# Vector-engine schedule of the edge pipeline: accumulate lag, position of the one-hot build, and its drain-time wait

A Trainium2 kernel in raw Bass, reviewed for correctness before it was run.

## The reference

~~~python
import numpy as np
import jax
import jax.numpy as jnp
def _softmax(x, axis=-1):
    return jax.nn.softmax(x, axis=axis)
def _gelu(x):
    return jax.nn.gelu(x, approximate=True)
def _silu(x):
    return jax.nn.silu(x)
def _sigmoid(x):
    return jax.nn.sigmoid(x)
def _layernorm(x, axis=-1, eps=1e-05):
    m = jnp.mean(x, axis=axis, keepdims=True)
    v = jnp.var(x, axis=axis, keepdims=True)
    return (x - m) / jnp.sqrt(v + eps)
def _scatter_add(tgt, idx, src, axis=0):
    return tgt.at[idx].add(src)
def _segment_sum(src, seg, n):
    return jax.ops.segment_sum(src, seg, n)
kernel_name = 'mk_gnn_resnorm_d1_gnn_r8_3ff2d0'
def setup_inputs(seed: int=0):
    np.random.seed(seed)
    _w = jnp.asarray
    def _rec_inputs():
        import jax
        import jax.numpy as jnp
        _gk = jax.random.key(seed)
        x = -0.0003713 + 1 * jax.random.normal(jax.random.fold_in(_gk, 1), (6250, 128), jnp.float32)
        _s = jax.random.randint(jax.random.fold_in(_gk, 2), (50000,), 0, 6250, jnp.int32)
        _d = jax.random.randint(jax.random.fold_in(_gk, 3), (50000,), 0, 6250, jnp.int32)
        _loop = jnp.arange(6250, dtype=jnp.int32)
        src = jnp.concatenate([_s, _d, _loop])
        dst = jnp.concatenate([_d, _s, _loop])
        _o = jnp.argsort(dst, stable=True)
        src = src[_o]
        dst = dst[_o]
        edge_attr_5 = 0.000254407 + 0.99978 * jax.random.normal(jax.random.fold_in(_gk, 11), (106250, 5), jnp.float32)
        return (x, src, dst, edge_attr_5)
    x, src, dst, edge_attr_5 = _rec_inputs()
    def _L0_gnn_setup():
        import jax, jax.numpy as jnp
        import numpy as np
        N_NODES = 12500
        N_EDGES = 200000
        D_IN = 128
        D_MSG = 128
        D_HID = 128
        D_EDGE = 5
        D_CAT = D_IN + D_MSG
        D_U1, D_U2, D_OUT = (214, 172, 128)
        def _leaky(x):
            return jax.nn.leaky_relu(x, negative_slope=0.01)
        key = jax.random.key(seed)
        ks = jax.random.split(key, 12)
        def kaiming(k, shape):
            fan_in = shape[1]
            gain = np.sqrt(2.0 / (1.0 + 0.01 ** 2))
            return jax.random.normal(k, shape, dtype=jnp.float32) * (gain / np.sqrt(fan_in))
        x = jax.random.normal(ks[0], (N_NODES, D_IN), dtype=jnp.float32)
        edge_index = jax.random.randint(ks[1], (2, N_EDGES), 0, N_NODES, dtype=jnp.int64)
        edge_attr = jax.random.normal(ks[2], (N_EDGES, D_EDGE), dtype=jnp.float32)
        return {'x': x, 'edge_index': edge_index, 'edge_attr': edge_attr, 'Wm1': kaiming(ks[3], (D_HID, D_EDGE)), 'bm1': jnp.zeros((D_HID,), jnp.float32), 'Wm2': kaiming(ks[4], (D_HID, D_HID)), 'bm2': jnp.zeros((D_HID,), jnp.float32), 'Wm3': kaiming(ks[5], (D_MSG, D_HID)), 'bm3': jnp.zeros((D_MSG,), jnp.float32), 'ln_g': jnp.ones((D_CAT,), jnp.float32), 'ln_b': jnp.zeros((D_CAT,), jnp.float32), 'Wu1': kaiming(ks[6], (D_U1, D_CAT)), 'bu1': jnp.zeros((D_U1,), jnp.float32), 'Wu2': kaiming(ks[7], (D_U2, D_U1)), 'bu2': jnp.zeros((D_U2,), jnp.float32), 'Wu3': kaiming(ks[8], (D_OUT, D_U2)), 'bu3': jnp.zeros((D_OUT,), jnp.float32)}
    _L0_gnn_all = _L0_gnn_setup()
    _L0_gnn_in = {k: v for k, v in _L0_gnn_all.items() if k in ('Wm1', 'bm1', 'Wm2', 'bm2', 'Wm3', 'bm3', 'ln_g', 'ln_b', 'Wu1', 'bu1', 'Wu2', 'bu2', 'Wu3', 'bu3')}
    del _L0_gnn_all
    return {'x': x, 'src': src, 'dst': dst, 'edge_attr_5': edge_attr_5, 'L0_gnn_Wm1': _L0_gnn_in['Wm1'], 'L0_gnn_bm1': _L0_gnn_in['bm1'], 'L0_gnn_Wm2': _L0_gnn_in['Wm2'], 'L0_gnn_bm2': _L0_gnn_in['bm2'], 'L0_gnn_Wm3': _L0_gnn_in['Wm3'], 'L0_gnn_bm3': _L0_gnn_in['bm3'], 'L0_gnn_ln_g': _L0_gnn_in['ln_g'], 'L0_gnn_ln_b': _L0_gnn_in['ln_b'], 'L0_gnn_Wu1': _L0_gnn_in['Wu1'], 'L0_gnn_bu1': _L0_gnn_in['bu1'], 'L0_gnn_Wu2': _L0_gnn_in['Wu2'], 'L0_gnn_bu2': _L0_gnn_in['bu2'], 'L0_gnn_Wu3': _L0_gnn_in['Wu3'], 'L0_gnn_bu3': _L0_gnn_in['bu3']}
def reference(x, src, dst, edge_attr_5, L0_gnn_Wm1, L0_gnn_bm1, L0_gnn_Wm2, L0_gnn_bm2, L0_gnn_Wm3, L0_gnn_bm3, L0_gnn_ln_g, L0_gnn_ln_b, L0_gnn_Wu1, L0_gnn_bu1, L0_gnn_Wu2, L0_gnn_bu2, L0_gnn_Wu3, L0_gnn_bu3):
    import jax
    import jax.numpy as jnp
    def _L0_gnn_ref(x, edge_index, edge_attr, Wm1, bm1, Wm2, bm2, Wm3, bm3, ln_g, ln_b, Wu1, bu1, Wu2, bu2, Wu3, bu3):
        import jax, jax.numpy as jnp
        import numpy as np
        N_NODES = 12500
        N_EDGES = 200000
        D_IN = 128
        D_MSG = 128
        D_HID = 128
        D_EDGE = 5
        D_CAT = D_IN + D_MSG
        D_U1, D_U2, D_OUT = (214, 172, 128)
        def _leaky(x):
            return jax.nn.leaky_relu(x, negative_slope=0.01)
        h = _leaky(edge_attr @ Wm1.T + bm1)
        h = _leaky(h @ Wm2.T + bm2)
        msg = h @ Wm3.T + bm3
        dst = edge_index[1]
        aggr = jax.ops.segment_sum(msg, dst, num_segments=x.shape[0])
        cat = jnp.concatenate([x, aggr], axis=-1)
        mu = jnp.mean(cat, axis=-1, keepdims=True)
        var = jnp.mean((cat - mu) ** 2, axis=-1, keepdims=True)
        nrm = (cat - mu) * jax.lax.rsqrt(var + 1e-05) * ln_g + ln_b
        u = _leaky(nrm @ Wu1.T + bu1)
        u = _leaky(u @ Wu2.T + bu2)
        return u @ Wu3.T + bu3
    edge_index = jnp.stack([src, dst])
    x = _layernorm(x + _L0_gnn_ref(x, edge_index, edge_attr_5, L0_gnn_Wm1, L0_gnn_bm1, L0_gnn_Wm2, L0_gnn_bm2, L0_gnn_Wm3, L0_gnn_bm3, L0_gnn_ln_g, L0_gnn_ln_b, L0_gnn_Wu1, L0_gnn_bu1, L0_gnn_Wu2, L0_gnn_bu2, L0_gnn_Wu3, L0_gnn_bu3), axis=-1)
    return x
_drawn_inputs = setup_inputs
def setup_inputs(seed=0):
    import zlib
    import numpy as np
    out = dict(_drawn_inputs(seed))
    spreads = {'L0_gnn_bm1': (0.0, 0.1),
     'L0_gnn_bm2': (0.0, 0.1),
     'L0_gnn_bm3': (0.0, 0.1),
     'L0_gnn_ln_g': (1.0, 0.2),
     'L0_gnn_ln_b': (0.0, 0.1),
     'L0_gnn_bu1': (0.0, 0.1),
     'L0_gnn_bu2': (0.0, 0.1),
     'L0_gnn_bu3': (0.0, 0.1)}
    factors = {}
    for name, (base, spread) in spreads.items():
        noise = np.random.default_rng([zlib.crc32(name.encode()), seed]).standard_normal(out[name].shape)
        drawn = base * np.exp(spread * noise) if base else spread * noise
        out[name] = jnp.asarray(drawn.astype(out[name].dtype))
    for name, factor in factors.items():
        out[name] = (out[name] * factor).astype(out[name].dtype)
    return out
~~~

## The kernel before

This version passed the check below.

Parts that the change does not touch are left out, as marked.

~~~python
import concourse.bass as bass
from concourse import mybir
from contextlib import ExitStack
import numpy as np
F32 = mybir.dt.float32
F32R = mybir.dt.float32r
BF16 = mybir.dt.bfloat16
I32 = mybir.dt.int32
ALU = mybir.AluOpType
ACT = mybir.ActivationFunctionType
AX = mybir.AxisListType
NODES, EDGES, D, DE = 6250, 106250, 128, 5
U1, U2 = 214, 172
P = 128
GT = 4
GE = GT * P
PIECE = 8192
PIECES = -(-EDGES // PIECE)
EPAD = PIECES * PIECE
GROUPS = EPAD // GE
TILES = EPAD // P
R = DE + 1
K54 = 9 * R
PC = R * PIECE // P
CHUNK = 2048
CG = CHUNK // GE
BODY = 2 * CG
TURNS = GROUPS // BODY
PG = PIECE // GE
W = D + 1
WH = D + 2
WL = WH + D
WIN = 64
NT = -(-NODES // P)
LASTROWS = NODES - (NT - 1) * P
ST = 4
SUPERS = -(-NT // ST)
H1, H2 = U1 // 2, U2 // 2
NB = 7
SLOPE = 0.01
EPS = 1e-5
def gnn_kernel(nc, ea, dst_t, dst_g, x, wm1, wm1t, bm1, wm2t, bm2, wm3t, bm3, ln_g, ln_b,
               wu1t, bu1, wu2t, bu2, wu3t, bu3, out):
    ctx = ExitStack()
    with ctx:
        def sb(name, shape, dt=F32):
            return ctx.enter_context(nc.sbuf_tensor(name, shape, dt))
        def sem(name):
            return ctx.enter_context(nc.semaphore(name))
        parts_dram = nc.dram_tensor("parts_dram", [PIECES, K54, PIECE], BF16)
        wparts_dram = nc.dram_tensor("wparts_dram", [3 * R, 2 * D], BF16)
        meta_dram = nc.dram_tensor("meta_dram", [3, GROUPS], I32)
        ps = ctx.enter_context(nc.psum_tensor("ps", [P, 8, 512], F32))
# ... lines 54 to 77 left out
        ea_part = sb("ea_part", [P, 3, PC], BF16)
        gmin = sb("gmin", [GROUPS // 2, 2], I32)
        gmax = sb("gmax", [GROUPS // 2, 2], I32)
        gpar = sb("gpar", [GROUPS // 2, 2], I32)
        ghalf = sb("ghalf", [GROUPS // 2, 2], I32)
        gmeta = sb("gmeta", [GROUPS // 2, 3, 2], I32)
        base_b = sb("base_b", [P, GROUPS], I32)
        meta_row = sb("meta_row", [1, 2 * GROUPS], I32)
        span_max = sb("span_max", [1, 1], I32)
        flag = sb("flag", [1, 1], I32)
# ... lines 88 to 115 left out
        o_sb = sb("o_sb", [P, 2, ST, D])
        gdst = shift[0:GROUPS // 2, :, :].rearrange("p a b -> p (a b)")[:, 0:2 * GE].bitcast(I32)\
            .rearrange("p (a e) -> p a e", a=2)
        node_iota = shift[:, :, :].rearrange("p a b -> p (a b)")[:, 0:NT * P]
# ... lines 120 to 151 left out
        onehot_ready = sem("onehot_ready")
        s3_done = sem("s3_done")
        acc_done = sem("acc_done")
        g_tile_in = sem("g_tile_in")
# ... lines 156 to 195 left out
        N_WEIGHTS, N_LATE = 5, 14
# ... lines 197 to 211 left out
        def _(sp):
# ... lines 213 to 251 left out
            with sp.If(general < 1):
# ... lines 253 to 257 left out
                def feed(q, first, store, load):
                    sp.wait_ge(parts_out, 48 * (q + 1))
                    load_chunk(q, 0, not first)
                    load_chunk(q, 1, not first)
                    load_chunk(q, 2, True)
                    if store:
# ... lines 264 to 307 left out
        def _(act):
# ... lines 309 to 323 left out
            with act.If(general < 1):
# ... lines 325 to 331 left out
                def high_part(g, j):
                    act.wait_ge(h2_ready, g + 1)
                    act.activation(h2_parts[:, j % 4, :, 0:D], h2[:, j % 4, :].rearrange("p (t f) -> p t f", t=GT),
                                   ACT.Copy).then_inc(hi_ready, 1)
                def act_edge_step(s, j, peeled, last=False):
                    if not peeled:
                        for value in (s - 1, s - 2, s + 1):
                            act.compute_val(value)
                    if not (peeled and s < 2) and not (last and s - 2 >= GROUPS):
                        second_relu(s - 2, (j - 2) % BODY)
                    if not (peeled and s < 3):
                        high_part(s - 3, (j - 3) % BODY)
                    if not last:
                        first_relu(s, j)
                for j in range(BODY):
                    act_edge_step(j, j, True)
                with act.Fori(1, TURNS) as i:
                    for j in range(BODY):
                        act_edge_step(i * BODY + j, j, False)
                for j in range(3):
                    act_edge_step(GROUPS + j, j, True, True)
            with act.Else():
                with act.Fori(0, TILES) as t:
# ... lines 355 to 368 left out
                n = tiles_of(s, 0, static) * P
                if static is None or static >= 1:
                    act.wait_ge(u1_done, 2 * s)
                for h in range(2):
                    act.wait_ge(t_done, 2 * s + h + 1)
                    act.activation(nrmT[:, h, 0:n], ps[:, 1 + h, 0:n], ACT.Identity,
                                   bias=lnb[:, h:h + 1], scale=lng[:, h:h + 1]).then_inc(nrmT_ready, 1)
            def add_bias(s, static, done, read, z, bank, bias, rows, ready):
                n = tiles_of(s, 0, static) * P
                for h in range(2):
                    act.wait_ge(done, 2 * s + h + 1)
                    if static is None or static >= 1:
                        act.wait_ge(read, 2 * s + h - 1)
                    act.activation(z[:, h, 0:n], ps[0:rows, bank + h, 0:n], ACT.Identity, bias=bias[:, h:h + 1])\
                        .then_inc(ready, 1)
            def normalise(s, q, par, static, half_):
                nt = tiles_of(s, q, static)
                t0 = from_tile(s, q)
                b = (par + q) % 2
                if half_ == 0:
                    act.wait_ge(rstd_ready, s + q + 1)
                    if static is None or static + q >= 2:
                        act.wait_ge(t_done, 2 * (s + q - 1))
                for t in range(nt):
                    src = msg[:, b, t, :] if half_ else x_sb[:, bass.ds(t0 + t, 1), :].rearrange("p a f -> p (a f)")
                    last = act.activation(nrm[:, b, t, half_ * D:(half_ + 1) * D], src, ACT.Identity,
                                          bias=mrs[:, b, t:t + 1], scale=rstd[:, b, t:t + 1])
                last.then_inc(nrm_ready, 1)
            def finish(s, q, par, static):
                nt = tiles_of(s, q, static)
                b = 1 - par
                act.wait_ge(yrstd_ready, s + q + 1)
                if static is None:
                    act.wait_ge(out_stored[b], (s + q - b) * 8)
                elif static + q >= 2:
                    act.wait_ge(out_stored[b], 16 * ((static + q - b) // 2))
                for t in range(nt):
                    last = act.activation(o_sb[:, b, t, :], y[:, b, t, :], ACT.Identity,
                                          bias=ymrs[:, b, t:t + 1], scale=yrstd[:, b, t:t + 1])
                last.then_inc(out_ready, 1)
            def act_step(s, par, has, static):
                if has(0):
                    scale_nrmT(s, static)
                if has(2):
                    copy_aggT(s, 2, static)
                if has(1):
                    normalise(s, 1, par, static, 0)
                if has(0):
                    add_bias(s, static, u1_done, u1_ready, z1, 3, bu1c, H1, z1_ready)
                if has(-1):
                    finish(s, -1, par, static)
                if has(1):
                    normalise(s, 1, par, static, 1)
                if has(0):
                    add_bias(s, static, u2_done, u2_ready, z2, 5, bu2c, H2, z2_ready)
            node_steps(act, act_step, -2, SUPERS)
        @block.gpsimd
        def _(pool):
            pool.memset(b2row[:, :], 0.0).then_inc(b2row_zero, 1)
            pool.iota(iota[:, :], pattern=[[1, P]], base=0, channel_multiplier=0,
                      allow_small_or_imprecise_dtypes=True).then_inc(consts, 1)
            pool.memset(zero_pc[:, :], 0.0).then_inc(split_step, 1)
            def split_quarter(q, n, first):
                pool.wait_ge(split_step, 3 * q + n + 1)
                if n == 0:
                    pool.wait_ge(ea_in, 16 * (q + 1))
                    if not first:
                        pool.wait_ge(parts_out, 48 * q)
                    pool.tensor_tensor(ea_part[:, 0, :], ea_sb[:, :], zero_pc[:, :], ALU.add).then_inc(split_step, 1)
                elif n == 1:
                    pool.tensor_tensor(ea_sb[:, :], ea_sb[:, :], ea_part[:, 0, :], ALU.subtract).then_inc(split_step, 1)
                elif n == 2:
                    pool.tensor_tensor(ea_part[:, 1, :], ea_sb[:, :], zero_pc[:, :], ALU.add).then_inc(split_step, 1)
                else:
                    pool.tensor_tensor(ea_part[:, 2, :], ea_sb[:, :], ea_part[:, 1, :], ALU.subtract).then_inc(parts_ready, 1)
            def split_piece(q, first):
                for n in range(4):
                    split_quarter(q, n, first)
            split_piece(0, True)
            pool.memset(h2_parts[:, :, :, D:D + 1].bitcast(F32), 1.0).then_inc(ones_ready, 1)
            pool.memset(h2_parts[:, :, :, D + 1:WH].bitcast(F32), 0.0).then_inc(ones_ready, 1)
            pool.memset(x_sb[:, NT - 1, :], 0.0).then_inc(x_zero, 1)
            pool.memset(ident[:, :], 0.0).then_inc(pool_ident, 1)
            pool.wait_ge(pool_ident, 1)
            pool.affine_select(out=ident[:, :], in_=ident[:, :], compare_op=ALU.not_equal, fill=1.0,
                               base=0, pattern=[[-1, P]], channel_multiplier=1).then_inc(pool_ident, 1)
            pool.memset(half[:, :], -0.5).then_inc(consts, 1)
            pool.memset(eps[:, :], EPS).then_inc(consts, 1)
            pool.memset(acc[:, 1, :, :], 0.0).then_inc(acc_zero, 1)
            pool.memset(acc[:, 0, NT // 2:NT, :], 0.0).then_inc(acc_zero, 1)
            pool.wait_ge(flag_ready, 1)
            general = pool.value_load(flag[0:1, 0:1], min_val=0, max_val=1)
            with pool.If(general < 1):
                def low_part(g, j):
                    pool.wait_ge(hi_ready, g + 1)
                    pool.tensor_tensor(h2_parts[:, j % 4, :, WH:WL], h2[:, j % 4, :].rearrange("p (t f) -> p t f", t=GT),
                                       h2_parts[:, j % 4, :, 0:D].bitcast(F32), ALU.subtract).then_inc(lo_ready, 1)
                def piece_turn(q, split):
                    for j in range(PG):
                        if split and j % 2 == 0 and j < 8:
                            split_quarter(q + 1, j // 2, False)
                        low_part(q * PG + j, j)
                piece_turn(0, True)
                with pool.Fori(1, PIECES - 1) as q:
                    piece_turn(q, True)
                piece_turn(PIECES - 1, False)
            with pool.Else():
                pool.iota(node_iota, pattern=[[1, NT * P]], base=0, channel_multiplier=0,
                          allow_small_or_imprecise_dtypes=True).then_inc(g_iota, 1)
                with pool.Fori(1, PIECES) as q:
                    split_piece(q, False)
                with pool.Fori(0, TILES) as t:
                    pool.wait_ge(g_hi_ready, t + 1)
                    pool.tensor_tensor(h2_parts[:, 0, 0, WH:WL], h2[:, 0, 0:P], h2_parts[:, 0, 0, 0:D].bitcast(F32),
                                       ALU.subtract).then_inc(g_lo_ready, 1)
            pool.wait_ge(late_in, 16 * N_LATE)
            pool.wait_ge(consts, 3)
            def add_bu3(s, par, static):
                nt = tiles_of(s, 0, static)
                if static is None or static >= 2:
                    pool.wait_ge(y_ready, s - 1)
                pool.tensor_tensor(xb[:, par, 0:nt, :], x_sb[:, bass.ds(from_tile(s, 0), nt), :],
                                   bu3b[:, :].unsqueeze(1).to_broadcast([P, nt, D]), ALU.add).then_inc(xb_ready, 1)
            def scales(n, nt, b, ready, step, used, used_per, used_from, mv_, r, m, done):
                pool.wait_ge(ready, n + 1)
                if used_from:
                    pool.wait_ge(used, (n - 1) * used_per)
                pool.tensor_tensor(r[:, b, 0:nt], mv_[:, 0:nt, 1], eps[:, 0:nt], ALU.add).then_inc(step, 1)
                pool.tensor_scalar(m[:, b, 0:nt], mv_[:, 0:nt, 0], -1.0, None, ALU.mult).then_inc(step, 1)
                pool.wait_ge(step, 3 * n + 2)
                pool.tensor_tensor(r[:, b, 0:nt], r[:, b, 0:nt], half[:, 0:nt], ALU.pow).then_inc(step, 1)
                pool.wait_ge(step, 3 * n + 3)
                pool.tensor_tensor(m[:, b, 0:nt], m[:, b, 0:nt], r[:, b, 0:nt], ALU.mult).then_inc(done, 1)
            def pool_step(s, par, has, static):
                if has(-1):
                    scales(s - 1, tiles_of(s, -1, static), 1 - par, ystats_ready, yrstd_step, out_ready, 1,
                           static is None or static >= 3, ymv, yrstd, ymrs, yrstd_ready)
                if has(2):
                    scales(s + 2, tiles_of(s, 2, static), par, stats_ready, rstd_step, nrm_ready, 2,
                           static is None or static >= 0, mv, rstd, mrs, rstd_ready)
                if has(0):
                    add_bu3(s, par, static)
            node_steps(pool, pool_step, -2, SUPERS)
        @block.vector
        def _(dve):
            dve.wait_ge(dst_in, 32)
            dve.tensor_reduce(gmin[:, :], gdst[:, :, :], AX.X, ALU.min).then_inc(meta_step, 1)
            dve.tensor_reduce(gmax[:, :], gdst[:, :, :], AX.X, ALU.max).then_inc(meta_step, 1)
            dve.wait_ge(meta_step, 2)
            dve.tensor_scalar(gmeta[:, 0, :], gmin[:, :], -WIN, None, ALU.bitwise_and).then_inc(meta_step, 1)
            dve.tensor_scalar(gpar[:, :], gmin[:, :], 6, 1, ALU.logical_shift_right, ALU.bitwise_and)
            dve.tensor_scalar(ghalf[:, :], gmin[:, :], 7, None, ALU.logical_shift_right).then_inc(meta_step, 1)
            dve.wait_ge(meta_step, 4)
            dve.tensor_tensor(gmeta[:, 2, :], gmax[:, :], gmeta[:, 0, :], ALU.subtract).then_inc(meta_step, 1)
            dve.scalar_tensor_tensor(out=gmeta[:, 1, :], in0=gpar[:, :], scalar=float(NT), in1=ghalf[:, :],
                                     op0=ALU.mult, op1=ALU.add).then_inc(meta_step, 1)
            dve.wait_ge(lin_mm, 1)
            dve.wait_ge(b2row_in, 16)
            dve.scalar_tensor_tensor(out=wres[:, 1, :], in0=ps[0:R, 7, 0:D], scalar=SLOPE, in1=b2row[:, :],
                                     op0=ALU.mult, op1=ALU.add)
            dve.tensor_copy(wres[:, 0, :], w1t[:, :]).then_inc(wsplit, 1)
            dve.wait_ge(wsplit, 1)
            for part in range(3):
                dve.tensor_copy(wpart[:, part, :, :], wres[:, :, :]).then_inc(wsplit, 1)
                if part < 2:
                    dve.wait_ge(wsplit, 2 + 2 * part)
                    dve.tensor_tensor(wres[:, :, :], wres[:, :, :], wpart[:, part, :, :], ALU.subtract).then_inc(wsplit, 1)
                    dve.wait_ge(wsplit, 3 + 2 * part)
            dve.memset(acc[:, 0, 0:NT // 2, :], 0.0).then_inc(acc_zero, 1)
            dve.wait_ge(meta_in, 32)
            dve.tensor_reduce(span_max[:, :], meta_row[:, GROUPS:2 * GROUPS], AX.X, ALU.max).then_inc(meta_step, 1)
            dve.wait_ge(meta_step, 7)
            dve.tensor_scalar(flag[:, :], span_max[:, :], float(P), None, ALU.is_ge).then_inc(flag_ready, 1)
            dve.tensor_tensor(dst_rel[:, :].rearrange("p (g t) -> p g t", t=GT),
                              dst_sb[:, :].rearrange("p (g t) -> p g t", t=GT),
                              base_b[:, :].unsqueeze(2).to_broadcast([P, GROUPS, GT]),
                              ALU.subtract).then_inc(rel_ready, 1)
            dve.wait_ge(acc_zero, 3)
            dve.wait_ge(rel_ready, 1)
            dve.wait_ge(consts, 1)
            dve.wait_ge(flag_ready, 1)
            general = dve.value_load(flag[0:1, 0:1], min_val=0, max_val=1)
            def leaky(out_, in_):
                return dve.scalar_tensor_tensor(out=out_, in0=in_, scalar=SLOPE, in1=in_, op0=ALU.mult, op1=ALU.max)
            def leaky_sum(out_, z, relu):
                return dve.scalar_tensor_tensor(out=out_, in0=z, scalar=SLOPE, in1=relu, op0=ALU.mult, op1=ALU.add)
            with dve.If(general < 1):
                def second_leaky(g, j):
                    dve.wait_ge(relu2_ready, g + 1)
                    leaky_sum(h2[:, j % 4, :], ps[:, 2 + j % 2, :], relu2[:, j % 2, :]).then_inc(h2_ready, 1)
                def make_onehot(g, j, last):
                    if last:
                        dve.wait_ge(s3_done, g - 1)
                    dve.tensor_tensor(onehot[:, j % 2, :].rearrange("p (t n) -> p t n", n=P),
                                      iota[:, :].unsqueeze(1).to_broadcast([P, GT, P]),
                                      dst_rel[:, bass.ds(g * GT, GT)].unsqueeze(2).to_broadcast([P, GT, P]),
                                      ALU.is_equal).then_inc(onehot_ready, 1)
                def window(g):
                    slot = dve.value_load(meta_row[0:1, bass.ds(g, 1)], min_val=0, max_val=2 * NT - 1)
                    return acc[:, :, :, :].rearrange("p a b c -> p (a b) c")[:, bass.ds(slot, 1), :]\
                        .rearrange("p a c -> p (a c)")
                def add_high(g, j, peeled, dst):
                    dve.wait_ge(s3_done, g + 1)
                    if not (peeled and g < 1):
                        dve.wait_ge(acc_done, g)
                    dve.tensor_tensor(dst, ps[:, 4 + j % 4, 0:W], dst, ALU.add).then_inc(acc_hi_done, 1)
                def add_low(g, j, dst):
                    dve.wait_ge(acc_hi_done, g + 1)
                    dst = dst[:, 0:D]
                    dve.tensor_tensor(dst, ps[:, 4 + j % 4, WH:WL], dst, ALU.add).then_inc(acc_done, 1)
                LAG = 6
                def dve_edge_step(s, j, peeled, last=False):
                    adds = not (peeled and s < LAG)
                    if not peeled:
                        for value in (s, s - LAG, s - LAG + 1):
                            dve.compute_val(value)
                    if adds:
                        dst = window(s - LAG)
                        add_high(s - LAG, (j - LAG) % BODY, peeled, dst)
                    if not (peeled and s < 1) and not (last and s - 1 >= GROUPS):
                        second_leaky(s - 1, (j - 1) % BODY)
                    if adds:
                        add_low(s - LAG, (j - LAG) % BODY, dst)
                    if not (peeled and s < 3) and not (last and s - 3 >= GROUPS):
                        make_onehot(s - 3, (j - 3) % BODY, last)
                for j in range(BODY):
                    dve_edge_step(j, j, True)
                with dve.Fori(1, TURNS) as i:
                    for j in range(BODY):
                        dve_edge_step(i * BODY + j, j, False)
                for j in range(LAG):
                    dve_edge_step(GROUPS + j, j, True, True)
                dve.wait_ge(acc_done, GROUPS)
            with dve.Else():
                dve.wait_ge(g_iota, 1)
                with dve.Fori(0, TILES) as t:
                    dve.wait_ge(g_relu2_ready, t + 1)
                    leaky_sum(h2[:, 0, 0:P], ps[:, 1, 0:P], relu2[:, 0, 0:P]).then_inc(g_h2_ready, 1)
                    for w in range(NB):
                        n = t * NB + w
                        dve.tensor_scalar(onehot[:, :, :].rearrange("p a b -> p (a b)")[:, 0:NB * P],
                                          node_iota[:, w * NB * P:(w + 1) * NB * P],
                                          dst_sb[:, bass.ds(t, 1)], None, ALU.is_equal).then_inc(g_onehot, 1)
                        dve.wait_ge(g_s3_done, n + 1)
                        for bank, (a, b) in enumerate([(0, 3), (3, 6), (6, NB)]):
                            dst = acc[:, 0, w * NB + a:w * NB + b, :]
                            last = dve.tensor_tensor(
                                dst, ps[:, 2 + bank, 0:(b - a) * WH].rearrange("p (a c) -> p a c", c=WH)[:, :, 0:W],
                                dst, ALU.add)
                        last.then_inc(g_acc_done, 1)
                        dve.wait_ge(g_acc_done, n + 1)
            dve.memset(shift[0:WIN, 0, :], 0.0).then_inc(edges_done, 1)
            dve.wait_ge(late_in, 16 * N_LATE)
            dve.wait_ge(shift_in[0], 32)
            dve.wait_ge(edges_done, 1)
            def gather(s, q, par, static):
                nt = tiles_of(s, q, static)
                t0 = from_tile(s, q)
                b = 1 - par
                if static is not None and static + q == 2:
                    dve.wait_ge(shift_in[1], 32)
                if static is None or static + q >= 2:
                    dve.wait_ge(a1_done, s + q - 1)
                dve.tensor_tensor(agg[:, b, 0:nt, :], acc[:, 0, bass.ds(t0, nt), :], shift[:, bass.ds(t0, nt), :],
                                  ALU.add).then_inc(agg_ready, 1)
            def x_stats(s, q, static):
                nt = tiles_of(s, q, static)
                t0 = from_tile(s, q)
                if static is None or static + q >= 1:
                    dve.wait_ge(stats_ready, s + q)
                for t in range(nt):
                    dve.bn_stats(bn[:, t, 0:6], x_sb[:, bass.ds(t0 + t, 1), :].rearrange("p a f -> p (a f)"))
            def messages(s, q, par, static):
                nt = tiles_of(s, q, static)
                b = par
                dve.wait_ge(a2_done, s + q + 1)
                dve.wait_ge(agg_ready, s + q + 1)
                if static is None or static + q >= 2:
                    dve.wait_ge(nrm_ready, 2 * (s + q - 1))
                if static is None or static + q >= 1:
                    dve.wait_ge(rstd_ready, s + q)
                for t in range(nt):
                    last = dve.scalar_tensor_tensor(out=msg[:, b, t, :], in0=bm3b[:, :], scalar=agg[:, b, t, D:W],
                                                    in1=ps[:, 0, t * P:(t + 1) * P], op0=ALU.mult, op1=ALU.add)
                last.then_inc(msg_ready, 1)
                dve.wait_ge(msg_ready, s + q + 1)
                for t in range(nt):
                    last = dve.bn_stats(bn[:, t, 6:12], msg[:, b, t, :])
                last.then_inc(bn_ready, 1)
            def moments(s, q, par, static):
                nt = tiles_of(s, q, static)
                for t in range(nt):
                    last = dve.bn_aggr(mv[:, t, :], bn[:, t, :])
                last.then_inc(stats_ready, 1)
            def mlp_leaky(s, static, z_ready, read, read_per, u, z, ready):
                n = tiles_of(s, 0, static) * P
                for h in range(2):
                    if h == 0 and (static is None or static >= 1):
                        dve.wait_ge(read, read_per * s)
                    dve.wait_ge(z_ready, 2 * s + h + 1)
                    leaky(u[:, h, 0:n], z[:, h, 0:n]).then_inc(ready, 1)
            def residual(s, q, par, static):
                nt = tiles_of(s, q, static)
                b = 1 - par
                dve.wait_ge(u3_done, s + q + 1)
                dve.wait_ge(xb_ready, s + q + 1)
                if static is None or static + q >= 2:
                    dve.wait_ge(out_ready, s + q - 1)
                dve.tensor_tensor(y[:, b, 0:nt, :], ps[:, 7, 0:nt * P].rearrange("p (t f) -> p t f", f=D),
                                  xb[:, b, 0:nt, :], ALU.add).then_inc(y_ready, 1)
                if static is None or static + q >= 1:
                    dve.wait_ge(yrstd_ready, s + q)
                dve.wait_ge(y_ready, s + q + 1)
                for t in range(nt):
                    last = dve.bn_stats(ybn[:, t, :], y[:, b, t, :])
                last.then_inc(ybn_ready, 1)
            def y_moments(s, q, par, static):
                nt = tiles_of(s, q, static)
                for t in range(nt):
                    last = dve.bn_aggr(ymv[:, t, :], ybn[:, t, :])
                last.then_inc(ystats_ready, 1)
            def dve_step(s, par, has, static):
                if has(-1):
                    residual(s, -1, par, static)
                    dve.wait_ge(ybn_ready, s)
                if has(2):
                    x_stats(s, 2, static)
                if has(-1):
                    y_moments(s, -1, par, static)
                if has(0):
                    mlp_leaky(s, static, z1_ready, u2_done, 2, u1, z1, u1_ready)
                if has(2):
                    messages(s, 2, par, static)
                    dve.wait_ge(bn_ready, s + 3)
                if has(3):
                    gather(s, 3, par, static)
                if has(2):
                    moments(s, 2, par, static)
                if has(0):
                    mlp_leaky(s, static, z2_ready, u3_done, 1, u2, z2, u2_ready)
            node_steps(dve, dve_step, -3, SUPERS)
        @block.tensor
        def _(pe):
            pe.wait_ge(weights_in, 16 * N_WEIGHTS)
            pe.matmul(ps[0:R, 7, 0:D], w1n[:, :], w2t[:, :], start=True, stop=True).then_inc(lin_mm, 1)
            pe.wait_ge(w54_in, 16)
            pe.wait_ge(flag_ready, 1)
            general = pe.value_load(flag[0:1, 0:1], min_val=0, max_val=1)
            with pe.If(general < 1):
                def layer1(g, j, turn):
                    if j % CG == 0:
                        pe.wait_ge(chunk_in[j // CG], 16 * (turn + 1))
                    e0 = (j % CG) * GE
                    pe.matmul(ps[:, j % 2, :], w54[:, 0, :], a54[:, j // CG, e0:e0 + GE],
                              start=True, stop=True).then_inc(s1_done, 1)
                def layer2(g, j, peeled):
                    if peeled and 2 <= g < 4:
                        pe.wait_ge(h2_ready, g - 1)
                    pe.wait_ge(h1_ready, g + 1)
                    for t in range(GT):
                        pe.matmul(ps[:, 2 + j % 2, t * P:(t + 1) * P], h1[:, j % 2, t * P:(t + 1) * P],
                                  w2t[:, :], start=t == 0, stop=False, skip_group_check=True)
                    for t in range(GT):
                        e0 = (j % CG) * GE + t * P
                        last = pe.matmul(ps[:, 2 + j % 2, t * P:(t + 1) * P], a54[:, j // CG, e0:e0 + P],
                                         w54[:, 1, :], start=False, stop=True, skip_group_check=True)
                    last.then_inc(s2_done, 1)
                def edge_sum(g, j):
                    pe.wait_ge(lo_ready, g + 1)
                    pe.wait_ge(onehot_ready, g + 1)
                    for t in range(GT):
                        last = pe.matmul(ps[:, 4 + j % 4, 0:WL], onehot[:, j % 2, t * P:(t + 1) * P],
                                         h2_parts[:, j % 4, t, :], start=t == 0, stop=t == GT - 1)
                    last.then_inc(s3_done, 1)
                LAG = 5
                def pe_edge_step(s, j, turn, peeled, last=False):
                    if not peeled:
                        for value in (s - 1, s - 4):
                            pe.compute_val(value)
                    if not (peeled and s < 2) and not (last and s - 2 >= GROUPS):
                        layer2(s - 2, (j - 2) % BODY, peeled)
                    if not last:
                        layer1(s, j, turn)
                    if not (peeled and s < LAG):
                        edge_sum(s - LAG, (j - LAG) % BODY)
                pe.wait_ge(ones_ready, 2)
                for j in range(BODY):
                    pe_edge_step(j, j, 0, True)
                with pe.Fori(1, TURNS) as i:
                    for j in range(BODY):
                        pe_edge_step(i * BODY + j, j, i, False)
                for j in range(LAG):
                    pe_edge_step(GROUPS + j, j, None, True, True)
            with pe.Else():
                pe.wait_ge(ones_ready, 2)
                pe.sem_inc(g_s2_done, 1)
                with pe.Fori(0, TILES) as t:
                    pe.wait_ge(g_tile_in, 16 * (t + 1))
                    pe.matmul(ps[:, 0, 0:P], w54[:, 0, :], a54[:, 0, 0:P], start=True, stop=True).then_inc(g_s1_done, 1)
                    pe.wait_ge(g_h1_ready, t + 1)
                    pe.matmul(ps[:, 1, 0:P], a54[:, 0, 0:P], w54[:, 1, :], start=True, stop=False)
                    pe.matmul(ps[:, 1, 0:P], h1[:, 0, 0:P], w2t[:, :], start=False, stop=True).then_inc(g_s2_done, 1)
                    pe.wait_ge(g_lo_ready, t + 1)
                    for w in range(NB):
                        pe.wait_ge(g_onehot, t * NB + w + 1)
                        for k in range(NB):
                            c0 = (k % 3) * WH
                            hot = onehot[:, k * P // GE, k * P % GE:k * P % GE + P]
                            pe.matmul(ps[:, 2 + k // 3, c0:c0 + WH], hot, h2_parts[:, 0, 0, 0:WH], start=True, stop=False)
                            last = pe.matmul(ps[:, 2 + k // 3, c0:c0 + D], hot, h2_parts[:, 0, 0, WH:WL],
                                             start=False, stop=True)
                        last.then_inc(g_s3_done, 1)
            pe.wait_ge(pool_ident, 2)
            pe.wait_ge(late_in, 16 * N_LATE)
            def transpose_agg(s, q, par, static):
# ... lines 784 to 817 left out
            def last_layer(s, q, static):
# ... lines 819 to 821 left out
                for k in range(2):
                    pe.wait_ge(u2_ready, 2 * (s + q) + k + 1)
                    for t in range(nt):
                        last = pe.matmul(ps[:, 7, t * P:(t + 1) * P], u2[:, k, t * P:(t + 1) * P], wu3[:, k, :],
                                         start=k == 0 and t == 0, stop=k == 1, skip_group_check=True)
                last.then_inc(u3_done, 1)
            def pe_step(s, par, has, static):
# ... lines 829 to 841 left out
def kernel(x, src, dst, edge_attr_5, L0_gnn_Wm1, L0_gnn_bm1, L0_gnn_Wm2, L0_gnn_bm2, L0_gnn_Wm3, L0_gnn_bm3,
# ... lines 843 to 853 left out
    arrays = {
        "ea": ea,
        "dst_t": tr(dst_pad.reshape(TILES, P)),
        "dst_g": dst_pad.reshape(GROUPS // 2, 2 * GE),
        "x": np.asarray(x),
        "wm1": np.asarray(L0_gnn_Wm1), "wm1t": tr(L0_gnn_Wm1), "bm1": np.asarray(L0_gnn_bm1),
# ... lines 860 to 867 left out
    args = [nc.dram_tensor(f"in_{k}", a.shape, mybir.dt.from_np(a.dtype), kind="ExternalInput").ap()
            for k, a in arrays.items()]
    out = nc.dram_tensor("out", (NODES, D), F32, kind="ExternalOutput").ap()
# ... lines 871 to 874 left out
~~~

## The change

The change shortens the lag of the accumulation on the Vector engine from six groups to five. It moves the one-hot build directly behind `add_high`, whose `s3_done` wait now covers the very group whose one-hot slot is being overwritten, so the separate drain-time wait in `make_onehot` can go. Two long operations now stand between `add_high` and `add_low`, which hides the `acc_hi_done` wait. The drain is one step shorter and matches the TensorE lag of five.

~~~diff
--- before.py
+++ after.py
@@ -555,11 +555,9 @@
             with dve.If(general < 1):
                 def second_leaky(g, j):
                     dve.wait_ge(relu2_ready, g + 1)
                     leaky_sum(h2[:, j % 4, :], ps[:, 2 + j % 2, :], relu2[:, j % 2, :]).then_inc(h2_ready, 1)
-                def make_onehot(g, j, last):
-                    if last:
-                        dve.wait_ge(s3_done, g - 1)
+                def make_onehot(g, j):
                     dve.tensor_tensor(onehot[:, j % 2, :].rearrange("p (t n) -> p t n", n=P),
                                       iota[:, :].unsqueeze(1).to_broadcast([P, GT, P]),
                                       dst_rel[:, bass.ds(g * GT, GT)].unsqueeze(2).to_broadcast([P, GT, P]),
                                       ALU.is_equal).then_inc(onehot_ready, 1)
@@ -575,23 +573,23 @@
                 def add_low(g, j, dst):
                     dve.wait_ge(acc_hi_done, g + 1)
                     dst = dst[:, 0:D]
                     dve.tensor_tensor(dst, ps[:, 4 + j % 4, WH:WL], dst, ALU.add).then_inc(acc_done, 1)
-                LAG = 6
+                LAG = 5
                 def dve_edge_step(s, j, peeled, last=False):
+                    if not peeled:
+                        for value in (s - LAG, s - LAG + 1, s):
+                            dve.compute_val(value)
                     adds = not (peeled and s < LAG)
-                    if not peeled:
-                        for value in (s, s - LAG, s - LAG + 1):
-                            dve.compute_val(value)
                     if adds:
                         dst = window(s - LAG)
                         add_high(s - LAG, (j - LAG) % BODY, peeled, dst)
+                    if not (peeled and s < 3) and not (last and s - 3 >= GROUPS):
+                        make_onehot(s - 3, (j - 3) % BODY)
                     if not (peeled and s < 1) and not (last and s - 1 >= GROUPS):
                         second_leaky(s - 1, (j - 1) % BODY)
                     if adds:
                         add_low(s - LAG, (j - LAG) % BODY, dst)
-                    if not (peeled and s < 3) and not (last and s - 3 >= GROUPS):
-                        make_onehot(s - 3, (j - 3) % BODY, last)
                 for j in range(BODY):
                     dve_edge_step(j, j, True)
                 with dve.Fori(1, TURNS) as i:
                     for j in range(BODY):
~~~

## The check

The check is the build for the chip, then a run in the instruction-level simulator with its race detector on. The run must end, and the outputs must be finite and agree with the reference within bounds. The ways it can end:

A. it passes
B. a data race: two accesses to the same memory (SBUF, PSUM or DRAM) that nothing orders, a PSUM bank conflict among them
C. a semaphore race: a wait that different increments can meet, or an increment or clear that is not ordered with a wait and can change what the wait sees
D. deadlock or hang: instructions wait on each other for ever, whether the build finds the cycle, the simulator stops, or the run times out
E. NaN or inf turns up in an output or on the way
F. wrong values: finite, but they differ from the reference by more than the check allows
G. a read of memory that was never written or still holds another tile's data, or an access out of bounds
H. the build refuses the kernel: no space, an operand or instruction that the hardware rules do not allow, or a check of the builder such as low-precision accumulation
I. the chip stops the program with an error

## The review, before the run

Step counts: `GROUPS` = 208, `BODY` = 8, `TURNS` = 26. At Vector step s the order is now `add_high(s-5)`, `make_onehot(s-3)`, `second_leaky(s-1)`, `add_low(s-5)`. TensorE step s runs `layer2(s-2)`, `layer1(s)`, `edge_sum(s-5)`. The ACT lines that define `first_relu` and `second_relu` are not shown. The `compute_val` list (s-1, s-2, s+1) matches waits on `s2_done`, `h2_ready` and `s1_done` only.

**One-hot slot (two deep).** `make_onehot(g)` overwrites the slot that `edge_sum(g-2)` reads. In the same step `add_high(g-2)` waits `s3_done >= g-1`, which is that matmul. Steps 3 and 4 fill fresh slots. The drain always has adds, so removing the explicit wait is safe.

**PSUM banks 4–7.** `edge_sum(g)` reuses the bank of g-4 and waits for `make_onehot(g)` at Vector step g+3. That follows `add_low(g-3)`, which `add_high(g-2)` confirmed through `acc_done`. Safe.

**acc.** `add_high` waits `acc_done >= g` and `add_low` waits `acc_hi_done >= g+1`. Safe.

**h2, h2_parts, relu2.** `second_leaky(g)` needs `relu2_ready`, hence `s2_done` of g. TensorE issues `layer2(g)` after `edge_sum(g-4)`, which waited `lo_ready >= g-3`. `relu2` is guarded by ACT's own `high_part(g-2)` wait before `second_relu(g)`. None of this depends on the moved line.

**Deadlock.** Vector step s waits for `edge_sum(s-5)` at TensorE step s. That needs one-hot s-5 (Vector step s-2), h2 of s-5 (Vector step s-4), and `layer2(s-2)` before it, which needs `first_relu(s-2)`. There is no cycle. The drain of five steps ends at group 207, and `acc_done` reaches 208.

**PSUM banks 2–3: least trust.** `layer2(g)` overwrites `ps[:, 2 + j % 2, :]` with `start=t == 0`. The last readers of that bank are `second_relu(g-2)` and `second_leaky(g-2)`.

TensorE waits for the Vector reader explicitly only under `if peeled and 2 <= g < 4`. For every g >= 4 the guard was indirect. `edge_sum(g-4)`, one TensorE step before `layer2(g)`, waits `onehot_ready >= g-3`, which is `make_onehot(g-4)` at Vector step g-1. In the old order that came after `second_leaky(g-2)` of the same step, so the count also proved the PSUM read finished. The boundary g < 4 fits this: `edge_sum(0)` first runs just before `layer2(4)`.

In the new order `make_onehot(g-4)` comes before `second_leaky(g-2)`. The count now proves only `second_leaky(g-3)`, one group short.

The other paths do not close the gap:
- `h1_ready >= g+1` comes from `first_relu(g)` at ACT step g. The `high_part` before it is g-3, so it proves `h2_ready >= g-2`, again one short. It does cover `second_relu(g-2)`.
- `lo_ready >= g-3` proves only group g-4.
- `chunk_in` concerns the `a54` loads, with no evident link to this read.

With numbers, g = 4: `layer2(4)` writes bank 2 after `onehot_ready >= 1`, `lo_ready >= 1` and `h1_ready >= 5`. `second_leaky(2)` reads bank 2 after `make_onehot(0)` has incremented. Nothing makes TensorE wait for `h2_ready >= 3`. The same hole exists for every later group.

The window is real. After `second_relu(2)`, ACT needs only two more activations before `first_relu(4)` releases TensorE. The Vector engine may still have an accumulate and a 512-column one-hot build ahead of its bank read. The Trainium skill's PSUM page says simultaneous access to one bank and quadrant by two engines is an error, not a stall. Even without overlap in time, the pair is an unordered read and overwrite.

**Shapes, dtypes, numerics.** Unchanged.

Restoring `second_leaky` before `make_onehot`, or making TensorE wait `h2_ready >= g-1` for every g >= 2, would close it.

A 5%, B 89%, C 1%, D 2%, E 0.5%, F 1.5%, G 0.5%, H 0.3%, I 0.2%.
Forecast: B.

## The result

The version failed with a data race.

~~~text
PsumBankConflict: PSUM bank conflict (core 0): PE WRITE(ps) and the earlier DVE READ(ps) both use PSUM bank 2, partitions 0-31, and nothing orders them: the earlier instruction is DVE instruction #22 and engine PE is only synchronized with DVE instructions through #21. Two engines may not access one 2048-byte PSUM bank within the same 32-partition quadrant at the same time, reads included and whether or not their bytes overlap (here partitions 0-127 on DVE and 0-127 on PE): the bank is one single-ported RAM per partition and the hardware does not arbitrate. On trn2 the NEFF runs to completion and NRT reports TRAINIUM_NC_ERROR_TYPE_PSUM_COLLISION (NRT_EXEC_COMPLETED_WITH_ERR, code 1004), a colliding read can return corrupted data and a colliding Activation or DVE write is mostly dropped; measured for every pairing of a PE write, an Activation read or write and a DVE read or write in one block, clean across quadrants and across banks. Order the two with a semaphore wait, or put them on different banks. (neuron-cc's scheduler fences such pairs, in a pass concourse does not run; Tile serializes the accesses to each PSUM bank.)
Prior Instruction I-1438 : DVE TensorScalarPtr wait:S[relu2_ready]>=3 out=[dt.float32@shared_set+3072:[[4096, 128], [1, 512]]] in=[dt.float32@ps_set+1024:[[4096, 128], [1, 512]], 0.01, dt.float32@shared_set+1024:[[4096, 128], [1, 512]]] op0=AluOpType.mult reverse0=False op1=AluOpType.add reverse1=False apply_transpose=False is_tensor_scalar_addr=False is_scalar_tensor_tensor=True is_tensor_tensor_scan=False negate_second_output=False  update:S[h2_ready]++1
Current Instruction I-2593 :  PE Matmult wait:S[h1_ready]>=5 out=[dt.float32@ps_set+1024:[[4096, 128], [1, 128]]] in=[dt.float32@w2t_set:[[128, 128], [1, 128]], dt.float32@shared_set:[[4096, 128], [1, 128]]] start_tensor_calc=True stop_tensor_calc=False tile_size=(128, 128) tile_position=(0, 0) 
~~~

## The repair

A later version passed the same check. Against the failing version:

~~~diff
--- before.py
+++ after.py
@@ -714,19 +714,19 @@
             general = pe.value_load(flag[0:1, 0:1], min_val=0, max_val=1)
             with pe.If(general < 1):
                 def layer1(g, j, turn):
                     if j % CG == 0:
                         pe.wait_ge(chunk_in[j // CG], 16 * (turn + 1))
                     e0 = (j % CG) * GE
                     pe.matmul(ps[:, j % 2, :], w54[:, 0, :], a54[:, j // CG, e0:e0 + GE],
                               start=True, stop=True).then_inc(s1_done, 1)
                 def layer2(g, j, peeled):
-                    if peeled and 2 <= g < 4:
+                    if not (peeled and g < 2):
                         pe.wait_ge(h2_ready, g - 1)
                     pe.wait_ge(h1_ready, g + 1)
                     for t in range(GT):
                         pe.matmul(ps[:, 2 + j % 2, t * P:(t + 1) * P], h1[:, j % 2, t * P:(t + 1) * P],
                                   w2t[:, :], start=t == 0, stop=False, skip_group_check=True)
                     for t in range(GT):
                         e0 = (j % CG) * GE + t * P
                         last = pe.matmul(ps[:, 2 + j % 2, t * P:(t + 1) * P], a54[:, j // CG, e0:e0 + P],
                                          w54[:, 1, :], start=False, stop=True, skip_group_check=True)
@@ -735,19 +735,19 @@
                     pe.wait_ge(lo_ready, g + 1)
                     pe.wait_ge(onehot_ready, g + 1)
                     for t in range(GT):
                         last = pe.matmul(ps[:, 4 + j % 4, 0:WL], onehot[:, j % 2, t * P:(t + 1) * P],
                                          h2_parts[:, j % 4, t, :], start=t == 0, stop=t == GT - 1)
                     last.then_inc(s3_done, 1)
                 LAG = 5
                 def pe_edge_step(s, j, turn, peeled, last=False):
                     if not peeled:
-                        for value in (s - 1, s - 4):
+                        for value in (s - 1, s - 3, s - 4):
                             pe.compute_val(value)
                     if not (peeled and s < 2) and not (last and s - 2 >= GROUPS):
                         layer2(s - 2, (j - 2) % BODY, peeled)
                     if not last:
                         layer1(s, j, turn)
                     if not (peeled and s < LAG):
                         edge_sum(s - LAG, (j - LAG) % BODY)
                 pe.wait_ge(ones_ready, 2)
                 for j in range(BODY):
~~~

## Which parts matter

Each of these was run through the same check:

- only the part of the repair at lines 723 to 723 (from `if peeled and 2 <= g < 4:`) of the failing version: passed the check
- only the part of the repair at lines 744 to 744 (from `for value in (s - 1, s - 4):`) of the failing version: failed with a data race, as before

## Why

**The fault.** The two instructions in the message identify themselves. The PE Matmult has `wait:S[h1_ready]>=5`, and `layer2` waits `h1_ready` at `g + 1`, so this is `layer2(4)`. Its output `ps_set+1024` lies two banks of 512 columns in, which is bank 2. The DVE instruction has `wait:S[relu2_ready]>=3`, and `second_leaky` waits `relu2_ready` at `g + 1`, so this is `second_leaky(2)`, reading the same bank.

TensorE waited for the Vector reader by name only under `if peeled and 2 <= g < 4:`. From g = 4 on the order was borrowed. `edge_sum(g-4)`, issued one TensorE step before `layer2(g)`, waits `onehot_ready` for `make_onehot(g-4)`, which runs in Vector step g-1.

- In the old order, that step ran `second_leaky(g-2)` first and `make_onehot(g-4)` last. The one-hot count therefore also proved that the PSUM read was over.
- The change put `make_onehot(s - 3, (j - 3) % BODY)` ahead of `second_leaky(s - 1, (j - 1) % BODY)`. The count now proves only `second_leaky(g-3)`, which reads the other bank of the pair.

The tool's numbers agree. Count the Vector compute instructions from one, leaving out waits and `value_load`. Eighteen come before the edge steps. Then `second_leaky(0)` is 19, `second_leaky(1)` is 20, `make_onehot(0)` is 21 and `second_leaky(2)` is 22. The message says PE is "only synchronized with DVE instructions through #21" and that the unordered one is "#22".

The other waits fall short too. `h1_ready >= 5` comes from `first_relu(4)`, behind `high_part(1)`, which waits `h2_ready >= 2`. Three is needed. `lo_ready >= 1` reaches only group 0.

**The repair.** Line 723 becomes `if not (peeled and g < 2):`. Now `pe.wait_ge(h2_ready, g - 1)` runs for every group from 2 on, in the peeled steps, the loop and the drain. The increment sits on `second_leaky` itself, so `layer2(g)` starts only after `second_leaky(g-2)` has finished reading the bank. This is a cure. It supplies the missing order and does not depend on where the Vector engine places the one-hot.

Line 744 adds `s - 3` to the `compute_val` list. That is the new wait's value inside the loop, since g is s-2 and g-1 is s-3. It orders nothing. The runs decide: line 723 alone passed, and line 744 alone failed as before.

The repair keeps the shorter `LAG = 5`, the moved one-hot and the removed `s3_done` wait, and the check passes with all three. None of them is wrong once TensorE holds its own wait.

**Not settled.** No run isolates the move from the lag change. That the move alone broke the order follows from the code, in which the borrowed path does not involve the Vector lag. The tool stopped at the first conflict, so the same gap at later groups also rests on the code. Putting `second_leaky` back before `make_onehot` was not run.

## On a chip

Harm is possible: the Trainium skill's PSUM page says hardware does not arbitrate a TensorE write against a VectorE read of one bank and quadrant, that the run ends with status 1004, and that colliding reads mostly return wrong data. The code leaves the two unordered, but whether they would overlap in time is not shown, because TensorE must also get through `edge_sum` and wait for ACT's `high_part` and `first_relu`.

## The review in hindsight

The review was right, down to the group and the bank. The deciding step was to list everything `layer2(g)` waits on and ask which Vector instruction each count proves: "The count now proves only `second_leaky(g-3)`, one group short." It then worked this out at g = 4, and its second remedy is the repair that passed.

One sentence is wrong. To show that the window is real, it says "The Vector engine may still have an accumulate and a 512-column one-hot build ahead of its bank read." The paragraphs before it rule that out. `layer2(g)` follows `edge_sum(g-4)`, which waited for `make_onehot(g-4)`, so the one-hot of that Vector step and the `add_high` before it have completed by then. At g = 4 the step has no accumulate at all, because adds start at s = 5. What can still be pending is `second_leaky(g-2)` itself. The window is narrower than stated, but the missing order is the same and the forecast does not change.

## What to carry to other kernels

When an instruction is moved within an engine's step, its semaphore count may also have been vouching for instructions that used to run before it. For each other engine that waits on that count, list what the count proved before and after the move, and check every buffer that engine then reads or overwrites. An explicit wait that appears only in the first trips, such as `if peeled and 2 <= g < 4:`, is a sign that later trips borrow their order from elsewhere. A wait on the reader's own semaphore, in every trip that reuses the buffer and at the count of the read that must be over, removes the dependence for that reader.
